# A change to a kernel

A Trainium2 kernel in raw Bass. Each change is traced through the code before it is run; then its result is given, and at the end why.

## The inputs

From the reference program:

~~~python
kernel_name = 'mk_vit_tower_cls_d1_tok_img4096_r4_efc593'
~~~

The reference program's inputs, by name, type and shape:

~~~text
x: float32 [64, 128, 64, 2]
cls_tok: float32 [1, 1, 1024]
L0_tok_log_dt: float32 [128]
L0_tok_B: float32 [128, 64, 2]
L0_tok_inv_A_real: float32 [128, 64]
L0_tok_A_imag: float32 [128, 64]
L0_attn_w_down: float32 [128, 1024]
L0_attn_b_down: float32 [128]
L0_attn_w_up: float32 [1024, 128]
L0_attn_b_up: float32 [1024]
L0_attn_gate1: float32 []
L0_attn_hy_in_w: float32 [552, 128]
L0_attn_hy_conv_w: float32 [288, 1, 7]
L0_attn_hy_conv_b: float32 [288]
L0_attn_hy_dt_bias: float32 [4]
L0_attn_hy_A_log: float32 [4]
L0_attn_hy_D: float32 [4]
L0_attn_hy_fcD_w: float32 [4, 256]
L0_attn_hy_norm_w: float32 [256]
L0_attn_hy_out_w: float32 [128, 256]
L0_ffn_base_W: float32 [1024, 1024]
L0_ffn_base_b: float32 [1024]
L0_ffn_router_W: float32 [15, 1024]
L0_ffn_router_b: float32 [15]
L0_ffn_A: float32 [8, 16, 1024]
L0_ffn_B: float32 [8, 1024, 16]
L0_ffn_expert_map: int32 [15]
~~~

## The kernel

This version passes the check below. Parts that the changes do not touch are left out, as marked.

~~~python
from contextlib import ExitStack
import numpy as np
import concourse.bass as bass
from concourse import mybir
F32 = mybir.dt.float32
F32R = mybir.dt.float32r
I32 = mybir.dt.int32
ALU = mybir.AluOpType
ACT = mybir.ActivationFunctionType
AX = mybir.AxisListType
P = 128
PI = float(np.pi)
# ... lines 13 to 18 left out
    def __init__(self, sem, per, unit=1):
        self.sem, self.per, self.unit = sem, per, unit
    def after(self, eng, n, j=None):
# ... lines 22 to 25 left out
def build(nc, x, cls_tok, log_dt, tok_B, inv_A_real, A_imag, w_down, b_down, w_up, b_up, gate1, in_w,
          conv_w, conv_b, dt_bias, A_log, hy_D, fcD_w, norm_w, out_w, base_W, base_b, router_W, router_b,
          lora_A, lora_B, expert_map, out, pairs=64):
    CS, NHT, NST, _ = x.shape
    DM, HID = w_down.shape
    KC = HID // P
    DIN = out_w.shape[1]
    NH = A_log.shape[0]
    HD = DIN // NH
    DST = (conv_w.shape[0] - DIN) // 2
    TAPS = conv_w.shape[2]
    NE, RK, _ = lora_A.shape
    NR = router_W.shape[0]
    FW = HID + P + NR + 1
# ... lines 40 to 47 stand in the diff
        def sb(name, shape, dt=F32, ctx=None):
            return (ctx or keep).enter_context(nc.sbuf_tensor(name, shape, dt))
        def sem(name):
            return keep.enter_context(nc.semaphore(name))
# ... lines 52 to 54 left out
        wu_hi = sb("wu_hi", [P, HID], F32R)
        wu_lo = sb("wu_lo", [P, HID], F32R)
# ... lines 57 to 64 stand in the diff
        earlier = sb("earlier", [P, P], F32R)
        later = sb("later", [P, P], F32R)
        m_lt = sb("m_lt", [P, CS])
        m_gt = sb("m_gt", [P, CS])
        row_sel = sb("row_sel", [P, P], F32R)
        up_bias = sb("up_bias", [P, HID], F32R)
        base_bias = sb("base_bias", [P, HID], F32R)
# ... lines 72 to 76 left out
        bdn = sb("bdn", [P, 1])
        al1 = sb("al1", [P, 1])
# ... lines 79 to 86 stand in the diff
        TCOS, TSIN = slice(32, 51), slice(51, 70)
        tables = nc.dram_tensor("tables", (NHT // 2, P, 2, NTAB), F32, kind="Internal").ap()
        T = sb("T", [P, 2, HID])
        HB = sb("HB", [P, 2, HID])
# ... lines 91 to 93 left out
        U = sb("U", [P, 2, 2, P])
        XI = sb("XI", [P, 2, P])
# ... lines 96 to 102 stand in the diff
            stage = [T[:, 0, :], T[:, 1, :], HB[:, 0, :], HB[:, 1, :], ts("st4", [P, HID])[:, :], ts("st5", [P, HID])[:, :]]
            NS = len(stage)
            inw_s = ts("inw_s", [P, 4, P])
            bc_s = ts("bc_s", [P, P])
            dt_s = ts("dt_s", [2 * NH, P])
# ... lines 108 to 111 left out
            gate = ts("gate", [P, 1])
            gt0 = ts("gt0", [P, 1])
            emap = ts("emap", [P, NR], I32)
            emf = ts("emf", [P, NR])
# ... lines 116 to 122 stand in the diff
            ai_s = ts("ai_s", [P, NST])
            ar_s = ts("ar_s", [P, NST])
            b_s = ts("b_s", [P, NST, 2])
            dup = ts("dup", [P, 4, NST, 2])
# ... lines 127 to 136 left out
            HCH = 16
# ... lines 138 to 147 left out
            def tsem(name):
                return tmp.enter_context(nc.semaphore(name))
# ... lines 150 to 154 left out
            s_bias, s_sel = tsem("s_bias"), tsem("s_sel")
# ... lines 156 to 159 left out
            loaded, count = [], [0] * NS
            for n, (kind, _) in enumerate(pieces):
# ... lines 162 to 170 stand in the diff
            for n, (kind, o) in enumerate(pieces):
                rows = NR if kind == "r" else P
                for g in range(2):
                    ks = slice(4 * g, 4 * g + 4)
                    src = [stage[n % NS][0:rows, (4 * g + k) * P:(4 * g + k + 1) * P] for k in range(4)]
# ... lines 176 to 180 left out
                    else:
                        hi, lo = (wu_hi, wu_lo) if kind == "u" else (lb_hi, lb_lo)
                        hi, lo = (w[:, 512 * g:512 * g + 512].rearrange("p (a b) -> p a b", a=4) for w in (hi, lo))
                        jobs.append((src, rows, hi, lo, 1.0, n))
# ... lines 185 to 191 stand in the diff
                def small(dst, src):
                    sp.dma_start(dst, src).then_inc(s_small, 16)
                sp.dma_start(ldt[:, :], log_dt.unsqueeze(0).broadcast_to([P, NHT])).then_inc(s_first, 16)
# ... lines 195 to 200 left out
                small(ow_s[:, :], out_w)
                small(nw[:, 0:1], norm_w[0:P].unsqueeze(1))
                small(nw[:, 1:2], norm_w[P:DIN].unsqueeze(1))
                cwr = conv_w.rearrange("c a k -> c (a k)")
# ... lines 205 to 212 stand in the diff
                small(alog[:, :], A_log.unsqueeze(0).broadcast_to([P, NH]))
                small(Dbc[:, :], hy_D.unsqueeze(0).broadcast_to([P, NH]))
                small(bdn[:, :], b_down.unsqueeze(1))
                small(gate[:, :], gate1.broadcast_to([P, 1]))
                n = pieces.index(("b", 0))
                st4 = stage[n].rearrange("p (a e r) -> p a e r", a=KC, e=NE)
                for e in range(NE):
                    sp.dma_start(st4[:, :, e, :], lora_B[e].rearrange("(a p) r -> p a r", p=P)).then_inc(s_ld[n], 16)
# ... lines 221 to 228 stand in the diff
                    sp.dma_start(tables[c * HCH // 2:(c + 1) * HCH // 2].rearrange("t f b k -> f t b k"),
                                 tab[:, c % 2, :, :].rearrange("f (t b) k -> f t b k", b=2)).then_inc(s_kept[c % 2], 16)
# ... lines 231 to 237 left out
                for k in range(2):
                    sp.wait_ge(s_kept[k], 16 * CHUNKS // 2)
            @block.gpsimd
            def _(pool):
                pool.memset(bc_s[:, :], 0.0).then_inc(s_zero, 1)
                pool.memset(cwb[:, :], 0.0).then_inc(s_zero, 1)
                pool.memset(cbb[:, :], 0.0).then_inc(s_zero, 1)
# ... lines 245 to 262 left out
                pool.iota(lst_i[:, 16:32], pattern=[[16, 16]], base=0, channel_multiplier=0).then_inc(s_consts, 1)
                for k, s in enumerate((512, 256, 768)):
# ... lines 265 to 276 stand in the diff
                pool.memset(U[:, :, :, :], 0.0)
                links = [0]
                def link(ins):
                    links[0] += 1
                    ins.then_inc(s_chain, 1)
                    pool.wait_ge(s_chain, links[0])
# ... lines 283 to 285 left out
                pool.wait_ge(s_small, 16 * NSMALL)
                link(pool.tensor_copy(emf[:, :], emap[:, :]))
                for e in range(NE):
                    pool.tensor_scalar(onehot[:, e, :], emf[:, :], float(e), None, ALU.is_equal).then_inc(s_onehot, 1)
# ... lines 290 to 297 stand in the diff
                    al, be = (v[n][:, hs].unsqueeze(2).broadcast_to([P, HCH, 16]) for n in ("al", "be"))
                    Vr, Vi, to = vre[:, c % 2], vim[:, c % 2], tab[:, c % 2]
# ... lines 300 to 307 left out
                    TT(to[:, :, TQ], to[:, :, TQ], py, ALU.subtract).then_inc(s_tab, 1)
                    pool.wait_ge(s_tab, 2 * c + 2)
            @block.tensor
            def _(pe):
# ... lines 312 to 317 left out
                pe.wait_ge(s_small, 16 * NSMALL)
# ... lines 319 to 329 left out
            def _(act):
# ... lines 331 to 334 left out
                def load(n):
# ... lines 336 to 341 left out
                    dst = st[0:NR, :] if kind == "r" else st
                    if kind == "u":
                        dst = st.rearrange("p (a d) -> p a d", a=KC)
                    act.dma_start(dst, dram[kind](o)).then_inc(s_ld[n % NS], 16)
# ... lines 346 to 350 left out
                act.activation(v["t1"][:, :], banks[7][:, P:2 * P], ACT.Exp).then_inc(s_exps, 1)
# ... lines 352 to 360 left out
                def evacuate(k, nxt):
                    src, m, dst, lo, scale, n = jobs[k]
                    act.wait_ge(s_wt, k + 1)
                    cols = banks[k % RING][:, 0:len(src) * m].rearrange("p (a b) -> p a b", b=m)
                    act.activation(dst, cols, ACT.Copy, scale=scale).then_inc(s_hi, 1)
# ... lines 366 to 382 left out
                for c in range(CHUNKS):
# ... lines 384 to 386 left out
                    else:
                        falls(c)
# ... lines 389 to 399 stand in the diff
                    for _ in range(PER_CHUNK):
                        nxt = evacuate(k, nxt)
# ... lines 402 to 406 left out
            def _(dve):
                cnt = [0]
                def link(ins):
                    cnt[0] += 1
                    ins.then_inc(s_dve, 1)
                    dve.wait_ge(s_dve, cnt[0])
# ... lines 413 to 425 left out
                for k, src in enumerate((ai_s[:, :], ar_s[:, :], b_s[:, :, 0], b_s[:, :, 1])):
                    dve.tensor_copy(dup[:, k, :, :], src.unsqueeze(2).broadcast_to([P, NST, 2])).then_inc(s_dup, 1)
# ... lines 428 to 537 left out
                def second_parts(n):
                    for k, (src, m, dst, lo, _, _) in enumerate(jobs):
# ... lines 540 to 547 left out
                        TT(lo, cols, dst.bitcast(F32), ALU.subtract).then_inc(s_lo, 1)
# ... lines 549 to 561 left out
        T2 = sb("T2", [P, HID])
        XM = sb("XM", [P, P])
        carried = nc.dram_tensor("carried", (TILES, P, HID + P), F32, kind="Internal").ap()
# ... lines 565 to 573 left out
        MV1 = sb("MV1", [P, 2])
        VE1 = sb("VE1", [P, 1])
# ... lines 576 to 592 stand in the diff
        HWS = sb("HWS", [P, 2, P], F32R)
        EX = sb("EX", [P, 2 * NH, CS])
# ... lines 595 to 620 left out
        bO = banks[0:3]
        bR = banks[2]
        SPLIT = (0, C1, C2, HID)
        RH, RL = HC, HC + P
        HT = slice(HC + FW - HID, HC + FW - HID + P)
# ... lines 626 to 636 stand in the diff
                   rt=1, sm=NSM, se=1, hw=1, trh=1, hwe=1, hwl=1, o=3, fin=4)
        S = {}
# ... lines 639 to 651 left out
        def inc(ins, name):
            ins.then_inc(S[name].sem, S[name].unit)
        def wait(eng, n, **at):
            for name, j in at.items():
                S[name].after(eng, n, j)
# ... lines 657 to 660 left out
        def v3(ap, b):
            return ap.rearrange("p (a b) -> p a b", b=b)
# ... lines 663 to 675 left out
        with nc.Block() as block:
            @block.sync
            def _(sp):
                def body(i, p):
                    if active(i, -1, CLS + 1) and not (isinstance(i, int) and not 1 < i + 1 < CLS):
                        load_x(i + 1, 1 - p)
                    if isinstance(i, int) and i == CLS:
                        wait(sp, i - 2, xh1=1)
                        wait_carry(sp, i - 2, p)
                        sp.dma_start(T[:, p, :], cls_tok[0].broadcast_to([P, HID])).then_inc(S["cls_in"].sem, 16)
                    if active(i, 5, TILES):
                        store(i - 5, 1 - p)
                    if active(i, 3, TILES):
                        src = at(carried, i - 3)
# ... lines 690 to 696 left out
                    if active(i, 0, TILES):
                        dst = at(carried, i)
# ... lines 699 to 706 left out
                def load_x(t, p):
# ... lines 708 to 711 left out
                    for b in range(2):
                        h = t * 2 + b
                        src = x[:, h, :, :].rearrange("c n r -> c (n r)") if isinstance(t, int) \
                            else x[:, bass.ds(h, 1), :, :].rearrange("c a n r -> c (a n r)")
                        sp.dma_start(XI[CS * b:CS * (b + 1), p, :], src).then_inc(x_in[p], 16)
                def store(t, p):
# ... lines 718 to 722 left out
                    for b in range(2):
                        row = t * 2 + b + 1
                        dst = out[:, row, :] if isinstance(t, int) else out[:, bass.ds(row, 1), :].rearrange("c a d -> c (a d)")
# ... lines 726 to 730 left out
            def _(pool):
                def body(i, p):
                    A, A1, D = active(i, 0, CLS), active(i, 0, TILES), active(i, 4, TILES)
                    H, G = active(i, 1, TILES + 2), active(i, 2, TILES + 2)
                    q, r, td = i - 1, i - 2, i - 4
# ... lines 736 to 794 left out
                    def root_2():
                        if D:
                            wait(pool, td, st2=4)
                            wait(pool, td - 1, xh2=1)
                            inc(pool.tensor_tensor(RS2[:, :], VE2[:, :], half_neg[:, 0:1], ALU.pow), "rs2")
                    def decays_back(part):
                        if H:
                            wait(pool, q, asp=2)
# ... lines 803 to 805 left out
                    def add_bc(s):
                        if H:
                            wait(pool, q, cbm=s)
                            if s > 1:
                                wait(pool, q, cbc=s - 1)
                            inc(pool.tensor_tensor(CB[:, :, s:CS], CB[:, :, s:CS], CM[:, s % 3, :, 0:CS - s], ALU.add), "cbc")
# ... lines 812 to 832 left out
            def _(act):
                def copy(dst, src, name, scale=1.0):
                    inc(act.activation(dst, src, ACT.Copy, scale=scale), name)
                def body(i, p):
                    A, A1 = active(i, 0, CLS), active(i, 0, TILES)
                    D, E = active(i, 4, TILES), active(i, 5, TILES)
                    H, G = active(i, 1, TILES + 2), active(i, 2, TILES + 2)
# ... lines 840 to 860 stand in the diff
                            if s > 3:
                                wait(act, q, cbc=s - 3)
                            else:
                                wait(act, q - 1, cbc=TAPS - 1)
# ... lines 865 to 876 left out
                    def norm_2():
                        if D:
                            wait(act, td, nm2=1, rs2=1, h1=2)
                            inc(act.activation(T2[:, :], HB[:, p, :], ACT.Identity, bias=NM2[:, 0:1], scale=RS2[:, 0:1]), "xh2")
                    def gated_hi():
                        if D:
                            wait(act, td, gt=1)
                            wait(act, td - 1, up=2)
# ... lines 885 to 890 left out
                    def keep_xs():
                        if G:
                            wait(act, r, trx=1)
# ... lines 894 to 905 left out
                    def exp_router():
                        if E:
                            wait(act, te, sm=2)
                            wait(act, te - 1, sm=NSM)
# ... lines 910 to 918 left out
                    def keep_y():
                        if G:
                            wait(act, r, tyn=1, mm=1)
                            wait(act, r - 1, outp=1)
                            copy(YT[:, :, :].rearrange("p a b -> p (a b)"), bZ[:, :], "yte")
                    def keep_w():
                        if E:
                            wait(act, te, trh=1)
                            wait(act, te - 1, o=3)
                            copy(HWS[:, 0, :], bR[:, HT], "hwe", scale=2.0)
                    def exp_dt():
                        if H:
                            wait(act, q, dtc=2)
# ... lines 932 to 940 stand in the diff
                            wait(act, i - 1, down=1)
                            copy(XHT[:, 4 * g:4 * g + 4, :], v3(bT[:, :], P), "xte")
                    def silu_x():
                        if H:
                            wait(act, q, conv=NCONV)
                            cx = CX[:, :, :, :].rearrange("p a b c -> p (a b c)")
                            inc(act.activation(cx, cx, ACT.Silu), "xs")
                    def silu_bc(k):
# ... lines 949 to 956 stand in the diff
                            wait(act, td - 2, o=3)
                            copy(XHI[:, p, 4 * g:4 * g + 4, :], v3(bT[:, :], P), "xhi")
                    def gelu():
                        if A1:
                            wait(act, i, down=1)
                            wait(act, i - 2, pin=3)
# ... lines 963 to 994 left out
                    keep_turned(1)
                    silu_x()
# ... lines 997 to 1002 stand in the diff
            @block.vector
            def _(dve):
                TT, TS, STT = dve.tensor_tensor, dve.tensor_scalar, dve.scalar_tensor_tensor
                def body(i, p):
                    A, A1 = active(i, 0, CLS), active(i, 0, TILES)
                    D, E = active(i, 4, TILES), active(i, 5, TILES)
                    H, G = active(i, 1, TILES + 2), active(i, 2, TILES + 2)
                    q, r, td, te = i - 1, i - 2, i - 4, i - 5
                    xd = XD[:, :, :].rearrange("p a b -> p (a b)")
                    def conv(s, c):
                        if H:
                            if s == 1:
                                wait(dve, q, conv0=2)
                            else:
                                wait(dve, q, conv=2 * (s - 2) + c + 1)
                            src = bX[:, :].rearrange("p (c g t) -> p c g t", c=2, g=4)[:, c]
# ... lines 1019 to 1021 left out
                    def softplus(j):
# ... lines 1023 to 1025 left out
                        if j > 0:
                            wait(dve, q, dtc=j)
# ... lines 1028 to 1034 stand in the diff
                            ins = STT(f["a"], f["x"], -1.0, f["x"], ALU.mult, ALU.min)
                        elif j == 2:
                            wait(dve, q, edt=1)
# ... lines 1038 to 1077 left out
                    def gram(d):
                        if G:
                            wait(dve, r, gram=1)
# ... lines 1081 to 1136 left out
                            inc(dve.tensor_copy(U[:, p, 1, :], bY[:, 0:P]), "u2")
                    def router(j):
# ... lines 1139 to 1165 left out
                        elif j == 8:
                            wait(dve, te - 1, trh=1)
                            inc(STT(HW[:, :].rearrange("p (e r) -> p e r", e=NE), bR[:, RH:RL].rearrange("p (e r) -> p e r", e=NE),
                                    RE[:, 0:1], WE[:, :].unsqueeze(2).broadcast_to([P, NE, RK]), ALU.mult, ALU.mult), "hw")
                    def stats_1(j):
                        if not A1:
                            return
                        if j < 2:
                            if isinstance(i, int) and i == CLS:
                                dve.wait_ge(S["cls_in"].sem, 16)
                            else:
                                wait(dve, i, hev=4)
# ... lines 1178 to 1191 left out
                    def gated_a():
                        if D:
                            wait(dve, td, fetched=2)
                            inc(TS(XM[:, :], XM[:, :], al1[:, 0:1], None, ALU.mult), "xms")
                    def gated_b():
                        if D:
                            wait(dve, td, xms=1)
                            wait(dve, r, outp=1)
                            wait(dve, td - 1, gth=1, gtl=1)
                            inc(STT(GT[:, :], bY[:, P:2 * P], be1[:, 0:1], XM[:, :], ALU.mult, ALU.add), "gt")
                    def residual(h):
                        if D:
# ... lines 1204 to 1210 stand in the diff
                        if j < 2:
                            wait(dve, td, h1=j + 1)
                            inc(dve.bn_stats(ST2[:, j, :], HB[:, p, HALF * j:HALF * (j + 1)]), "st2")
                        elif j == 2:
                            wait(dve, td, st2=2)
                            apart(dve)
                            inc(dve.bn_aggr(MV2[:, :], ST2[:, :, :].rearrange("p a b -> p (a b)")), "st2")
                        else:
                            wait(dve, td, st2=3)
                            inc(TS(VE2[:, :], MV2[:, 1:2], EPS, None, ALU.add), "st2")
                    def shift_2():
                        if D:
                            wait(dve, td, rs2=1)
                            wait(dve, td - 1, xh2=1)
                            inc(STT(NM2[:, :], MV2[:, 0:1], -1.0, RS2[:, 0:1], ALU.mult, ALU.mult), "nm2")
                    def split_lo(g):
                        if D:
                            wait(dve, td, xhi=g + 1)
                            wait(dve, td - 2, o=3)
                            ks = slice(4 * g, 4 * g + 4)
                            inc(TT(XLO[:, p, ks, :], v3(bT[:, :], P), XHI[:, p, ks, :].bitcast(F32), ALU.subtract), "xlo")
                    def decays_forth(part):
                        if H:
                            wait(dve, q, asp=part + 1)
# ... lines 1235 to 1237 left out
                    def split_decays(part):
                        if H:
                            if part == 0:
                                wait(dve, q, dtc=NDT)
                                wait(dve, r, rb=2, rf=2)
                                inc(dve.tensor_copy(AS[:, 0], SP16["aa"][:, :, :, :]), "asp")
                            else:
                                wait(dve, q, asp=1)
                                inc(TT(AS[:, 1], SP16["aa"][:, :, :, :], AS[:, 0].bitcast(F32), ALU.subtract), "asp")
                    def final(h):
                        if E:
                            wait(dve, te, o=h + 1)
                            if h == 2:
                                wait(dve, te, fin=1)
                            c = slice(SPLIT[h], SPLIT[h + 1])
                            inc(TT(HB[:, 1 - p, c], bO[h][:, 0:SPLIT[h + 1] - SPLIT[h]], HB[:, 1 - p, c], ALU.add), "fin")
                    def add_base():
                        if E:
                            wait(dve, te, rt=1)
# ... lines 1257 to 1333 left out
            def _(pe):
                mm, tr = pe.matmul, pe.transpose
                def body(i, p):
                    A, A1 = active(i, 0, CLS), active(i, 0, TILES)
                    D, E = active(i, 4, TILES), active(i, 5, TILES)
                    H, G = active(i, 1, TILES + 2), active(i, 2, TILES + 2)
                    q, r, td, te = i - 1, i - 2, i - 4, i - 5
# ... lines 1341 to 1347 left out
                    def route(a, b):
                        if E:
                            if a == 0:
                                wait(pe, te, xlo=2)
# ... lines 1352 to 1366 stand in the diff
                            wait(pe, te, hw=1, fin=1)
                            inc(tr(bR[:, HT], HW[:, :], ident[:, :]), "trh")
                    def lora(h):
                        if E:
                            wait(pe, te, hwl=1)
                            c = slice(SPLIT[h], SPLIT[h + 1])
                            o = bO[h][:, 0:SPLIT[h + 1] - SPLIT[h]]
                            mm(o, HWS[:, 0, :], lb_hi[:, c], start=(h == 2), stop=False)
                            mm(o, HWS[:, 1, :], lb_hi[:, c], start=False, stop=False)
# ... lines 1376 to 1391 stand in the diff
                                wait(pe, td, xh2=1)
                                bT_free(TURN_D)
                            else:
                                wait(pe, td, xlo=1)
# ... lines 1396 to 1408 left out
                    def bT_free(user):
                        if user == TURN_D:
                            wait(pe, min(i, CLS) if isinstance(i, int) else i, xte=2)
# ... lines 1412 to 1418 stand in the diff
                            wait(pe, min(i - 1, CLS) if isinstance(i, int) else i - 1, xte=2)
                    def s4d(b):
                        if A:
                            if b == 0:
                                wait(pe, i, xtc=1, wsum=1, wi=2, vsum=1)
                            else:
                                wait(pe, i, hev=2)
# ... lines 1426 to 1429 left out
                    def down():
                        if A1:
# ... lines 1432 to 1437 stand in the diff
                    def turn_x():
                        if A:
                            wait_x(pe, i, p)
                            wait(pe, i, xswap=1)
                            wait(pe, i - 1, gelu=1)
# ... lines 1443 to 1451 left out
                    def project_bc():
                        if H:
                            wait(pe, min(q, TILES - 1) if isinstance(i, int) else q, gelu=1)
# ... lines 1455 to 1469 stand in the diff
                        wait(pe, r - 1, u2=1)
                    def turn_xs():
                        if G:
                            wait(pe, r, xs=1, conv=NCONV)
                            for a in range(2):
                                for c in range(2):
                                    ins = tr(bX[:, (2 * a + c) * P:(2 * a + c + 1) * P],
                                             CX[:, c, 2 * a:2 * a + 2, :].rearrange("p g t -> p (g t)"), ident[:, :])
# ... lines 1478 to 1484 stand in the diff
                                       CX[:, c, 2 * a:2 * a + 2, :].rearrange("p g t -> p (g t)"),
# ... lines 1486 to 1493 stand in the diff
                        if G:
                            wait(pe, r, rf=2, rb=2, sz=1)
# ... lines 1496 to 1501 left out
                    def mix():
                        if G:
                            wait(pe, r, mm=1, xse=1)
# ... lines 1505 to 1520 left out
                    def project_out():
                        if G:
                            wait(pe, r, yte=1, g4=2, dd=1)
                            yt = YT[:, :, :].rearrange("p a b -> p (a b)")
                            for c in range(2):
                                ins = mm(bY[:, 0:256], owT[:, c, :], yt[:, 256 * c:256 * (c + 1)], start=(c == 0), stop=(c == 1))
                            inc(ins, "outp")
                    grams()
# ... lines 1529 to 1534 stand in the diff
                    bases(1, 1, 2)
                    route(1, 2)
# ... lines 1537 to 1549 left out
                    turn_y()
                    bases(0, 4, 5)
# ... lines 1552 to 1563 stand in the diff
                    bases(1, 5, 6)
                    turn_h()
# ... lines 1566 to 1574 left out
                UP, TURN_A, TURN_D = range(3)
# ... lines 1576 to 1598 left out
~~~

## The check

Each version is built for the chip and then run in the instruction-level simulator with its race detector on. The run must end, and the outputs must be finite and agree with the reference within bounds. A version can fail by a data race, a semaphore race, a deadlock, NaN or inf, wrong values, a read of memory that it has not written, or a refusal by the build. The simulator fills memory that was never written with NaN and refuses most reads of bytes that still belong to an earlier tile.

## Change 1, to the kernel above

~~~diff
--- before.py
+++ after.py
@@ -40,8 +40,8 @@
     HALF = HID // 2
     C1, C2 = 392, 784
     HC = HID - C2
-    BCP = 48
-    BIAS_ROWS, BIAS_LO = 64, 32
+    BCP = 64
+    LOW, HIGH = slice(0, 64), slice(64, P)
     TILES = pairs + 1
     CLS = pairs
     with ExitStack() as keep:
@@ -57,8 +57,8 @@
         lb_hi = sb("lb_hi", [P, HID], F32R)
         lb_lo = sb("lb_lo", [P, HID], F32R)
         wx = sb("wx", [P, DIN])
-        wbc = sb("wbc", [P, BCP + 2 * NH])
-        wz = sb("wz", [P, DIN])
+        wbc = sb("wbc", [P, BCP])
+        wz = sb("wz", [P, DIN + 2 * NH])
         fcT = sb("fcT", [P, 2, NH])
         owT = sb("owT", [P, 2, DM])
         ident = sb("ident", [P, P])
@@ -79,8 +79,8 @@
         be1 = sb("be1", [P, 1])
         cw = sb("cw", [P, 2, TAPS])
         cb = sb("cb", [P, 2])
-        cwb = sb("cwb", [BCP, TAPS])
-        cbb = sb("cbb", [BCP, 1])
+        cwb = sb("cwb", [P, TAPS])
+        cbb = sb("cbb", [P, 1])
         half_neg = sb("half_neg", [P, 2])
         TP, TQ, TJR, TJI = slice(0, 16), slice(16, 32), slice(32, 48), slice(51, 67)
         TSR, TSI, NTAB = slice(48, 51), slice(67, 70), 70
@@ -96,7 +96,9 @@
         TB = sb("TB", [P, 2, 2, NTAB])
         x_in = [sem("x_in_even"), sem("x_in_odd")]
         s_kept = [sem(f"s_kept{i}") for i in range(2)]
-        banks = [keep.enter_context(nc.psum_tensor(f"bank{i}", [P, 512], F32)) for i in range(8)]
+        banks = [keep.enter_context(nc.psum_tensor(f"bank{i}", [P, 512], F32)) for i in range(5)]
+        bXYZ = keep.enter_context(nc.psum_tensor("bXYZ", [P, 1536], F32))
+        banks += [bXYZ[:, 512 * k:512 * (k + 1)] for k in range(3)]
         with ExitStack() as tmp:
             def ts(name, shape, dt=F32):
                 return sb(name, shape, dt, tmp)
@@ -116,7 +118,7 @@
             half_pi = ts("half_pi", [P, 1])
             omt = ts("omt", [P, NHT])
             ones = ts("ones", [P, P])
-            bias_s = ts("bias_s", [BIAS_ROWS, 2, HID])
+            bias_s = ts("bias_s", [P, 2, HID])
             earlier0 = ts("earlier0", [P, P])
             later0 = ts("later0", [P, P])
             evm = ts("evm", [P, NST])
@@ -162,9 +164,9 @@
                 count[n % NS] += 16 * (NE if kind == "b" else 1)
                 loaded.append(count[n % NS])
             jobs = [([inw_s[:, 2, :], inw_s[:, 3, :]], P, wx[:, :].rearrange("p (a b) -> p a b", a=2), None, 1.0, -1),
-                    ([inw_s[:, 0, :], inw_s[:, 1, :]], P, wz[:, :].rearrange("p (a b) -> p a b", a=2), None, 1.0, -1),
+                    ([inw_s[:, 0, :], inw_s[:, 1, :]], P, wz[:, 0:DIN].rearrange("p (a b) -> p a b", a=2), None, 1.0, -1),
                     ([bc_s[0:BCP, :]], BCP, wbc[:, 0:BCP].unsqueeze(1), None, 1.0, -1),
-                    ([dt_s[:, :]], 2 * NH, wbc[:, BCP:BCP + 2 * NH].unsqueeze(1), None, 1.0, -1),
+                    ([dt_s[:, :]], 2 * NH, wz[:, DIN:DIN + 2 * NH].unsqueeze(1), None, 1.0, -1),
                     ([fc_s[:, 0:P], fc_s[:, P:DIN]], NH, fcT[:, :, :], None, 1.0, -1),
                     ([ow_s[:, 0:P]], P, owT[:, 0:1, :], None, nw[:, 0:1], -1),
                     ([ow_s[:, P:DIN]], P, owT[:, 1:2, :], None, nw[:, 1:2], -1)]
@@ -185,7 +187,7 @@
             splits = np.cumsum([j[3] is not None for j in jobs]).tolist()
             last_job = {j[5]: k for k, j in enumerate(jobs)}
             RING, SMALL_JOBS, PER_CHUNK = 4, 7, 3
-            NSMALL, CHUNKS = 25, NHT // HCH
+            NSMALL, CHUNKS = 29, NHT // HCH
             block = tmp.enter_context(nc.Block())
             @block.sync
             def _(sp):
@@ -205,8 +207,8 @@
                 for c in range(2):
                     small(cw[:, c, :], cwr[c * P:(c + 1) * P, :])
                     small(cb[:, c:c + 1], conv_b[c * P:(c + 1) * P].unsqueeze(1))
-                small(bias_s[:, 0, :], b_up.unsqueeze(0).broadcast_to([BIAS_ROWS, HID]))
-                small(bias_s[:, 1, :], base_b.unsqueeze(0).broadcast_to([BIAS_ROWS, HID]))
+                small(bias_s[:, 0, :], b_up.unsqueeze(0).broadcast_to([P, HID]))
+                small(bias_s[:, 1, :], base_b.unsqueeze(0).broadcast_to([P, HID]))
                 small(rbias[:, :], router_b.unsqueeze(0).broadcast_to([P, NR]))
                 small(emap[:, :], expert_map.unsqueeze(0).broadcast_to([P, NR]))
                 small(dtb[:, :], dt_bias.unsqueeze(0).broadcast_to([P, NH]))
@@ -221,8 +223,9 @@
                 sp.wait_ge(s_zero, 3)
                 for k in range(2):
                     small(bc_s[32 * k:32 * k + DST, :], in_w[2 * DIN + DST * k:2 * DIN + DST * (k + 1), :])
-                    small(cwb[32 * k:32 * k + DST, :], cwr[DIN + DST * k:DIN + DST * (k + 1), :])
-                    small(cbb[32 * k:32 * k + DST, :], conv_b[DIN + DST * k:DIN + DST * (k + 1)].unsqueeze(1))
+                    for r0 in (32 * k, 64 + 32 * k):
+                        small(cwb[r0:r0 + DST, :], cwr[DIN + DST * k:DIN + DST * (k + 1), :])
+                        small(cbb[r0:r0 + DST, :], conv_b[DIN + DST * k:DIN + DST * (k + 1)].unsqueeze(1))
                 for c in range(CHUNKS):
                     sp.wait_ge(s_tab, 2 * c + 2)
                     sp.wait_ge(s_vals, 4 * c + 4)
@@ -265,12 +268,10 @@
                     pool.iota(lst_i[:, 32 + k:33 + k], pattern=[[1, 1]], base=s,
                               channel_multiplier=0).then_inc(s_consts, 1)
                 pool.memset(row_sel[:, :].bitcast(F32), 0.0).then_inc(s_sel, 1)
-                pool.memset(up_bias[:, :].bitcast(F32), 0.0).then_inc(s_sel, 1)
-                pool.memset(base_bias[:, :].bitcast(F32), 0.0).then_inc(s_sel, 1)
-                pool.wait_ge(s_sel, 3)
-                for k, row in enumerate((0, BIAS_LO)):
+                pool.wait_ge(s_sel, 1)
+                for k, row in enumerate((0, 32, 64, 96)):
                     pool.memset(row_sel[row:row + 1, :].bitcast(F32), 1.0).then_inc(s_sel, 1)
-                    pool.wait_ge(s_sel, 4 + k)
+                    pool.wait_ge(s_sel, 2 + k)
                 pool.memset(half_neg[:, :], -0.5)
                 pool.memset(GF[:, :, :], 0.0)
                 pool.memset(GB[:, :, :], 0.0)
@@ -290,8 +291,8 @@
                 pool.wait_ge(s_onehot, NE)
                 pool.wait_ge(s_bias, 2)
                 for k, dst in enumerate((up_bias, base_bias)):
-                    lo = slice(BIAS_LO, BIAS_ROWS)
-                    link(TT(dst[lo, :], bias_s[lo, k, :], dst[lo, :].bitcast(F32), ALU.subtract))
+                    for lo in (slice(32, 64), slice(96, P)):
+                        link(TT(dst[lo, :], bias_s[lo, k, :], dst[lo, :].bitcast(F32), ALU.subtract))
                 pool.wait_ge(s_albe, 1)
                 for c in range(CHUNKS):
                     hs = slice(c * HCH, (c + 1) * HCH)
@@ -389,11 +390,10 @@
                         waves(c)
                     if c == 0:
                         act.wait_ge(s_small, 16 * NSMALL)
-                        act.wait_ge(s_sel, 3)
                         act.activation(alog[:, :], alog[:, :], ACT.Exp).then_inc(s_exps, 1)
                         act.activation(gt0[:, :], gate[:, :], ACT.Exp, scale=-1.0).then_inc(s_exps, 1)
-                        act.activation(up_bias[0:BIAS_ROWS, :], bias_s[:, 0, :], ACT.Copy).then_inc(s_bias, 1)
-                        act.activation(base_bias[0:BIAS_ROWS, :], bias_s[:, 1, :], ACT.Copy).then_inc(s_bias, 1)
+                        act.activation(up_bias[:, :], bias_s[:, 0, :], ACT.Copy).then_inc(s_bias, 1)
+                        act.activation(base_bias[:, :], bias_s[:, 1, :], ACT.Copy).then_inc(s_bias, 1)
                         while k < SMALL_JOBS:
                             nxt = evacuate(k, nxt)
                             k += 1
@@ -576,17 +576,17 @@
         RS1 = sb("RS1", [P, 1])
         SD1 = sb("SD1", [P, 1])
         CX = sb("CX", [P, 2, 4, CS])
-        CB = sb("CB", [BCP, 4, CS])
+        CB = sb("CB", [P, 2, CS])
         XS = sb("XS", [P, 2 * 4 * CS])
-        BT = sb("BT", [DST, 4 * CS])
-        CT = sb("CT", [DST, 4 * CS])
+        BT = sb("BT", [P, 2 * CS])
+        CT = sb("CT", [P, 2 * CS])
         SZ = sb("SZ", [P, 512])
         SQ = sb("SQ", [P, 256])
         RF = sb("RF", [P, 2, 2 * NH, CS], F32R)
         RB = sb("RB", [P, 2, 2 * NH, CS], F32R)
         AS = sb("AS", [P, 2, 2, 2, NH], F32R)
-        CR = sb("CR", [BCP, 4, CS])
-        CM = sb("CM", [BCP, 3, 4, CS])
+        CR = sb("CR", [P, 2, CS])
+        CM = sb("CM", [P, 3, 2, CS])
         NM1 = sb("NM1", [P, 1])
         NM2 = sb("NM2", [P, 1])
         GTS = sb("GTS", [P, 2, P], F32R)
@@ -626,11 +626,13 @@
         bK = banks[3]
         bT = banks[4]
         bX, bY, bZ = banks[5], banks[6], banks[7]
-        FC0 = 4 * CS + 16
+        FC0 = 2 * CS
+        ZW, Z0 = DIN + 2 * NH, 512 - CS * 4 - 2 * NH
+        zd = bXYZ[:, 512 + Z0:512 + Z0 + 2 * ZW].rearrange("p (a k) -> p a k", k=ZW)
         NCONV, NDT, NSM = 2 * (TAPS - 1), 13, 8
         per = dict(cls_in=(1, 16), xswap=1, xt=1, xtc=1, wr=1, wi=2, wsum=1, v1=1, v2=1, vsum=1,
                    km=2, hev=4, st1=4, rs1=1, sd1=1, nm1=1, xh1=1, tt=1, tr1=2, xte=2, down=1, gelu=1,
-                   pin=3, xms=1, conv0=4, conv=NCONV, cbm=TAPS - 1, cbc=TAPS - 1, dtc=NDT, asp=2, edt=1, xs=3, sz=1, trx=1, gram=1, xse=1,
+                   pin=3, xms=1, conv0=4, conv=NCONV, cbm=TAPS - 1, cbc=TAPS - 1, dtc=NDT, asp=2, edt=1, xs=4, sz=1, trx=1, gram=1, xse=1,
                    rf=2, rb=2, seg=1, ex=1, g4=2, dd=1, nf=1, nb=1, ns=1, mm=1, xd=1, yy=1, y1=1, yz=1, sq=2,
                    ms=1, rs=1, yn=2, tyn=1, yte=1, outp=1, u2=1, gt=1, gth=1, gtl=1,
                    fetched=(2, 16), up=2, h1=2, st2=4, rs2=1, nm2=1, xh2=1, tr2=2, xhi=2, xlo=2,
@@ -840,21 +842,21 @@
                     q, r, td, te = i - 1, i - 2, i - 4, i - 5
                     def conv_first(c):
                         if H:
-                            wait(act, q, pin=1 if c < 2 else 2)
+                            wait(act, q, pin=1 if c < 2 else 3)
                             wait(act, q - 1, trx=1, gram=1)
                             if c < 2:
                                 src = bX[:, :].rearrange("p (c g t) -> p c g t", c=2, g=4)[:, c]
                                 inc(act.activation(CX[:, c], src, ACT.Identity, bias=cb[:, c:c + 1],
                                                    scale=cw[:, c, TAPS - 1:TAPS]), "conv0")
                             else:
-                                src = bY[0:BCP, 0:256].rearrange("p (g t) -> p g t", g=4)
+                                src = bY[:, 0:2 * CS].rearrange("p (g t) -> p g t", g=2)
                                 inc(act.activation(CB[:, :, :], src, ACT.Identity, bias=cbb[:, 0:1],
                                                    scale=cwb[:, TAPS - 1:TAPS]), "conv0")
                     def keep_bc():
                         if H:
-                            wait(act, q, pin=2)
+                            wait(act, q, pin=3)
                             wait(act, q - 1, cbm=TAPS - 1)
-                            copy(CR[:, :, :], bY[0:BCP, 0:256].rearrange("p (g t) -> p g t", g=4), "conv0")
+                            copy(CR[:, :, :], bY[:, 0:2 * CS].rearrange("p (g t) -> p g t", g=2), "conv0")
                     def scale_bc(s):
                         if H:
                             wait(act, q, conv0=4)
@@ -932,9 +934,9 @@
                             inc(act.activation(SP16["u"][:, :, :, :], SP16["a"][:, :, :, :], ACT.Exp), "edt")
                     def silu_z():
                         if H:
-                            wait(act, q, pin=3)
+                            wait(act, q, pin=3, dtc=1)
                             wait(act, r, yz=1)
-                            inc(act.activation(SZ[:, :], bZ[:, :], ACT.Silu), "sz")
+                            inc(act.activation(v3(SZ[:, :], DIN), zd[:, :, 0:DIN], ACT.Silu), "sz")
                     def keep_turned(g):
                         if A1:
                             wait(act, i, tr1=g + 1)
@@ -949,8 +951,13 @@
                         if H:
                             wait(act, q, cbc=TAPS - 1)
                             wait(act, r, gram=1)
-                            n = slice(32 * k, 32 * k + DST)
-                            inc(act.activation((BT, CT)[k][:, :], CB[n, :, :].rearrange("p b c -> p (b c)"), ACT.Silu), "xs")
+                            cb_ = CB[:, :, :].rearrange("p b c -> p (b c)")
+                            if k == 0:
+                                ins = act.activation(BT[:, :], cb_, ACT.Silu)
+                            else:
+                                n = 64 * (k - 1)
+                                ins = act.activation(CT[n:n + DST, :], cb_[n + 32:n + 32 + DST, :], ACT.Silu)
+                            inc(ins, "xs")
                     def split_hi(g):
                         if D:
                             wait(act, td, tr2=g + 1)
@@ -997,6 +1004,7 @@
                     split_hi(0)
                     silu_bc(0)
                     silu_bc(1)
+                    silu_bc(2)
                     split_hi(1)
                     gelu()
                 iterations(act, body)
@@ -1028,7 +1036,7 @@
                         if j == 0:
                             wait(dve, q, conv0=4)
                             wait(dve, q - 1, nb=1)
-                            ins = TT(f["x"], bY[:, 256:272].rearrange("p (a d h) -> p d a h", a=2, d=2),
+                            ins = TT(f["x"], zd[:, :, DIN:ZW].rearrange("p a (d h) -> p d a h", d=2),
                                      dtb[:, :].unsqueeze(1).unsqueeze(1).broadcast_to([P, 2, 2, NH]), ALU.add)
                         elif j == 1:
                             wait(dve, q - 1, edt=1)
@@ -1204,7 +1212,7 @@
                             wait(dve, td, up=h + 1, fetched=2)
                             wait_stored(dve, td - 2, p)
                             c = slice(HALF * h, HALF * (h + 1))
-                            inc(TT(HB[:, p, c], bT[:, :], T2[:, c], ALU.add), "h1")
+                            inc(TT(HB[:, p, c], (bT, bK)[h][:, :], T2[:, c], ALU.add), "h1")
                     def stats_2(j):
                         if not D:
                             return
@@ -1352,15 +1360,18 @@
                                 wait(pe, te - 1, hwl=1, fin=4)
                             ins = ffn(C2, FW, bR, range(a, b))
                             if a == 0:
-                                mm(bR[:, 0:HC], row_sel[:, :], base_bias[:, C2:HID], start=False, stop=False)
+                                mm(bR[:, 0:HC], row_sel[LOW, :], base_bias[LOW, C2:HID], start=False, stop=False)
                             if b == KC:
                                 inc(ins, "rt")
+                    def bias_base():
+                        if E:
+                            wait(pe, te - 1, fin=3)
+                            for h, half in enumerate((LOW, HIGH)):
+                                mm(bO[h][:, 0:C1], row_sel[half, :], base_bias[half, C1 * h:C1 * (h + 1)], start=True, stop=False)
                     def bases(h, a, b):
                         if E:
                             if a == 0:
                                 wait(pe, te, xlo=2)
-                                wait(pe, te - 1, fin=h + 2)
-                                mm(bO[h][:, 0:C1], row_sel[:, :], base_bias[:, C1 * h:C1 * (h + 1)], start=True, stop=False)
                             ffn(C1 * h, C1 * (h + 1), bO[h], range(a, b))
                     def turn_h():
                         if E:
@@ -1376,16 +1387,22 @@
                             inc(mm(o, HWS[:, 0, :], lb_lo[:, c], start=False, stop=True), "o")
                     def up(h):
                         if D:
-                            if h == 0:
-                                wait(pe, td, gtl=1)
-                                bT_free(UP)
+                            wait(pe, td, gtl=1)
+                            c, bU = slice(HALF * h, HALF * (h + 1)), (bT, bK)[h]
+                            mm(bU[:, :], GTS[:, 0, :], wu_hi[:, c], start=False, stop=False)
+                            mm(bU[:, :], GTS[:, 1, :], wu_hi[:, c], start=False, stop=False)
+                            inc(mm(bU[:, :], GTS[:, 0, :], wu_lo[:, c], start=False, stop=True), "up")
+                    def bias_up():
+                        if D:
+                            bT_free(UP)
+                            if A:
+                                wait(pe, i, hev=4)
                             else:
-                                wait(pe, td, h1=1)
-                            c = slice(HALF * h, HALF * (h + 1))
-                            mm(bT[:, :], row_sel[:, :], up_bias[:, c], start=True, stop=False)
-                            mm(bT[:, :], GTS[:, 0, :], wu_hi[:, c], start=False, stop=False)
-                            mm(bT[:, :], GTS[:, 1, :], wu_hi[:, c], start=False, stop=False)
-                            inc(mm(bT[:, :], GTS[:, 0, :], wu_lo[:, c], start=False, stop=True), "up")
+                                wait(pe, min(i - 1, CLS), gelu=1)
+                            wait(pe, td - 1, h1=2)
+                            for h, half in enumerate((LOW, HIGH)):
+                                mm((bT, bK)[h][:, :], row_sel[half, :], up_bias[half, HALF * h:HALF * (h + 1)],
+                                   start=True, stop=False)
                     def turn_d(g):
                         if D:
                             if g == 0:
@@ -1412,7 +1429,7 @@
                             wait(pe, td, h1=2)
                         elif user == TURN_A:
                             if D:
-                                wait(pe, td, h1=2)
+                                wait(pe, td, h1=1)
                             wait(pe, td - 1, xlo=2)
                         else:
                             wait(pe, td - 1, xlo=2)
@@ -1432,6 +1449,8 @@
                             wait(pe, i, xte=2)
                             if A:
                                 wait(pe, i, hev=4)
+                            if D:
+                                wait(pe, td, h1=2)
                             for k in range(KC):
                                 ins = mm(bK[:, 0:P], wdT[:, k, :], XHT[:, k, :], start=(k == 0), stop=(k == KC - 1))
                             inc(ins, "down")
@@ -1455,15 +1474,15 @@
                             wait(pe, r, u2=1)
                             wait(pe, td, gt=1)
                             for a in range(2):
-                                mm(bY[:, 256 + 8 * a:264 + 8 * a], U[:, 1 - p, a, :], wbc[:, BCP:BCP + 2 * NH],
-                                   start=True, stop=True)
-                            inc(mm(bY[0:BCP, 0:256], wbc[:, 0:BCP], u, start=True, stop=True), "pin")
+                                ins = mm(bY[BCP * a:BCP * (a + 1), 0:2 * CS], wbc[:, :], U[:, 1 - p, a, :], start=True, stop=True)
+                            inc(ins, "pin")
                     def project_z():
                         if H:
                             u_ready()
-                            wait(pe, r, yte=1)
+                            wait(pe, r, yte=1, u2=1)
+                            wait(pe, td, gt=1)
                             for a in range(2):
-                                ins = mm(bZ[:, 256 * a:256 * (a + 1)], U[:, 1 - p, a, :], wz[:, :], start=True, stop=True)
+                                ins = mm(zd[:, a, :], U[:, 1 - p, a, :], wz[:, :], start=True, stop=True)
                             inc(ins, "pin")
                     def u_ready():
                         wait(pe, min(q, TILES - 1) if isinstance(i, int) else q, gelu=1)
@@ -1478,7 +1497,7 @@
                             inc(ins, "trx")
                     def grams():
                         if G:
-                            wait(pe, r, dtc=1, xs=3, conv=NCONV)
+                            wait(pe, r, dtc=1, xs=4, conv=NCONV, sz=1)
                             for a in range(2):
                                 for c in range(2):
                                     mm(bY[:, FC0 + NH * a:FC0 + NH * (a + 1)],
@@ -1486,8 +1505,8 @@
                                        fcT[:, c, :], start=(c == 0), stop=(c == 1))
                             for a in range(2):
                                 for b in range(2):
-                                    c = slice(P * a + CS * b, P * a + CS * (b + 1))
-                                    ins = mm(bY[CS * b:CS * (b + 1), CS * a:CS * (a + 1)], BT[:, c], CT[:, c],
+                                    n, c = slice(64 * a, 64 * a + DST), slice(CS * b, CS * (b + 1))
+                                    ins = mm(bY[CS * b:CS * (b + 1), CS * a:CS * (a + 1)], BT[n, c], CT[n, c],
                                              start=True, stop=True)
                             inc(ins, "gram")
                     def decay_sums():
@@ -1529,6 +1548,7 @@
                     turn_xs()
                     decay_sums()
                     turn_x()
+                    bias_base()
                     bases(0, 0, 1)
                     route(0, 1)
                     bases(1, 0, 1)
@@ -1552,12 +1572,13 @@
                     bases(1, 2, 3)
                     project_out()
                     bases(0, 5, 6)
+                    project_z()
                     project_bc()
+                    bias_up()
                     up(0)
                     bases(1, 3, 4)
                     bases(0, 6, 7)
                     up(1)
-                    project_z()
                     bases(1, 4, 5)
                     turn_a(0)
                     bases(0, 7, 8)
~~~

### Trace

1. Hunks in order.
   - Constants: `BCP` 64, `LOW`/`HIGH`.
   - Weights: dt columns move from `wbc` to `wz`; `cwb`/`cbb` get 128 rows.
   - PSUM: banks 5 to 7 become slices of `bXYZ`.
   - Setup: `bias_s` on all partitions, jobs 1 and 3, `NSMALL` 29, four `row_sel` rows, pool lo rows in two blocks, ACT bias copies over all rows without `s_sel`.
   - Tiles `CB`, `BT`, `CT`, `CR`, `CM` take a new layout.
   - `FC0`, `zd` and `xs=4` are set.
   - ACT: `conv_first`, `keep_bc`, `silu_z`, three `silu_bc`.
   - DVE: `softplus(0)` and `residual` sources.
   - PE: `bias_base`, `bias_up`, `up(1)` into `bK`, `bT_free`, `down`, `project_bc`, `project_z` moved earlier, `grams`.

2. Space. PSUM is 5 banks plus 1536 fp32 (6 KiB, 3 banks), which is 8. In SBUF `wbc` grows by 8 floats and `wz` by 8, while `CB`, `CR`, `CM`, `BT` and `CT` halve per partition. More rows cost nothing per partition. Space falls.

3. `zd` arithmetic. The old dt slice `256 + 8*a` gives 2*NH = 8, and `bX` viewed as c=2, g=4, t=CS over 512 gives CS = 64. So ZW = 264, Z0 = 512-256-8 = 248, and `zd` covers bXYZ columns 760 to 1287. Block a=0 is 760..1023 (bank 6, local 248..511); a=1 is 1024..1287 (bank 7, local 0..263). Each matmul output stays in one bank, as the Trainium skill requires. The ACT and DVE reads span two banks, which the skill's errata notes allow for reads.

4. Setup counts. Small DMAs in the k loop were 2*3 = 6 and are now 2*(1+4) = 10, so 25+4 = 29 agrees. Rows outside the loaded ones are zero from the three `s_zero` memsets; `bc_s` rows 48..63 are zero too, so `wbc[:, 48:64]` is written by job 2 with zeros. `dt_s` goes to `wz[:, 256:264]`, which `project_z` reads under that name.

5. Bias setup. `row_sel`: memset gives `s_sel` 1, then the k-th row gives 2+k, up to 5; waits match. Is the dropped `act.wait_ge(s_sel, 3)` needed? It ordered the ACT copy after the bias memsets, and these are gone. ACT writes all 128 rows; the pool waits `s_bias` 2 and then subtracts in place on rows 32..63 and 96..127. Rows 0 and 64 hold the rounded high part, 32 and 96 the rest. Each 64-row half therefore sums high plus low, and all unselected rows are finite times zero.

6. `project_bc`. Output `bY[64a:64a+64, 0:128]`, lhsT `wbc` [128,64], rhs [128,128]. Both have `start=True` on different quadrants, so nothing is lost. Data of z at 248..511 in bank 6 keeps its bytes: the skill says `first_mm` clears bits, not data, and z is no longer accumulating.

7. The pin order, with x first, becomes x 1, z 2, bc 3. `conv_first(2)` and `keep_bc` now wait `pin=3`, so they read after bc. `silu_z` at `pin=3` also follows z.

8. Does `project_z` overwrite live data in `bY`? `project_out` writes 0..255, overlapping 248..255, and `u2` and `gt` read them. `project_z` waits `u2=1` for r and `gt=1` for td. Bank 7 is covered by `yte=1`. In the other direction, the next iteration's `grams` waits `dtc=1, xs=4, sz=1` before writing bank 6, and `decay_sums` waits `sz=1`. Both directions close.

9. ACT against DVE on banks 6 and 7. `softplus(0)` waits `conv0=4`, which ends ACT's reads of `bY`; `silu_z` waits `dtc=1`, which ends the DVE read. Could `silu_z` be queued ahead of `keep_bc` and deadlock? The ACT call list there is left out. z formerly came last of the three projections, so a later position is natural, but no printed line settles it.

10. B and C layout. `CB` rows 64a+0..15 are B, 64a+32..47 are C. `BT` copies all rows; `silu_bc(1)` moves 32..47 to 0..15 and `silu_bc(2)` 96..111 to 64..79. `grams` reads `BT[n, c]` and `CT[n, c]` with n = 64a..64a+15, all written. The three calls plus `silu_x` make `xs` 4, and `grams` waits all four; `turn_xs` needs only the first.

11. `FC0` = 128, columns 128..135, clear of the gram block 0..127. `project_out` overwrites them only after `g4=2, dd=1`. The reader lines are left out.

12. Row tiles in `grams`: a=0 uses array rows at 0, a=1 rows at 64, both into bank 6. The skill warns that different row tiles must not write one bank × quadrant at once. The issue order is (a0,b0), (a0,b1), (a1,b0), (a1,b1): the adjacent pair that changes row tile writes quadrants 2-3 and then 0-1. The pair sharing quadrants 0-1 has one whole matmul between its members, and the skill says matmuls start and complete in program order. That makes overlap unlikely but is not a semaphore; a residual risk. The two bias pairs go to different banks (0/1 and 4/3).

13. `bias_up`. For bT, `bT_free(UP)`. For bK: `hev=4` when A, else `gelu` of min(i-1, CLS). First trip with D, i=4: hev of tile 4. Middle trips have A true. i=64: A false, gelu 63. i=65 on: gelu 64. The previous `residual(1)` is covered by `td - 1, h1=2`. Is `hev=4` reachable? s4d must precede `turn_a(0)`, whose input follows `hev`, and no s4d appears in the printed run from `project_out` to `turn_a(0)`; so it is issued earlier on PE. The engine that evacuates it is left out.

14. `up` adds into both banks with `start=False`; between `bias_up` and `up(1)` only `bases` into banks 1 and 0 run. `residual` reads bT then bK. `turn_a` needs bT only, hence `h1=1`; `down` writes bK and gains `h1=2`; `turn_d` keeps `h1=2`. s4d of the next tile follows `down` on PE, so it is also after `residual(1)`. Removing `up(1)`'s `h1=1` is sound, as it no longer shares bT.

15. `bias_base` waits `te - 1, fin=3`, the stronger of the old `fin=2` and `fin=3`; `bases` keeps `xlo=2`. `route`'s wait for `fin=4` stays. Bias columns are 0..391 with LOW, 392..783 with HIGH, as before.

16. Weighing. No printed line yields a fault. Riskiest is z sharing bank 6 with the bc, gram and out results; `wait(pe, r, yte=1, u2=1)`, the `gt` wait and `sz=1` in `grams` close it. Remaining doubts are the unseen ACT order behind `dtc=1` and `hev=4`, and the row tiles in `grams`. The forecast is a pass.

Verdict before the run: it passes the check (chance of passing: 75 in 100).

### Result

The version failed with a data race.

~~~text
PsumBankConflict: PSUM bank conflict (core 0): PE WRITE(bXYZ) and the earlier PE WRITE(bXYZ) both use PSUM bank 6, partitions 0-31, and nothing orders them: the earlier instruction is PE instruction #173 and engine PE is only synchronized with PE instructions through #160. PSUM collision: two Tensor Engine matmuls from different row tiles (stationary operands at SBUF partitions 0 and 64, tiling mode 32x64) write the same PSUM bank quadrant (partitions 0-63 and 0-63) without ordering. The PE array runs different row tiles of one tiling mode concurrently; on trn2 this is NRT error 1004 (PSUM_COLLISION) at 4 or more fp32 columns per matmul and silently wrong sums at 1-2 columns.
Prior Instruction I-7259 :  PE Matmult out=[dt.float32@bXYZ_set+512:[[1536, 64], [1, 64]]] in=[dt.float32@CT_set:[[128, 16], [1, 64]], dt.float32@BT_set:[[128, 16], [1, 64]]] start_tensor_calc=True stop_tensor_calc=True tile_size=(32, 64) tile_position=(0, 0) 
Current Instruction I-7261 :  PE Matmult out=[dt.float32@bXYZ_set+576:[[1536, 64], [1, 64]]] in=[dt.float32@CT_set+8192:[[128, 16], [1, 64]], dt.float32@BT_set+8192:[[128, 16], [1, 64]]] start_tensor_calc=True stop_tensor_calc=True tile_size=(32, 64) tile_position=(64, 0) 
~~~

## Trying a fix

Step 12 found this pair and left it as a residual risk. I-7259 is `grams` a=0, b=0 at tile (0, 0); I-7261 is a=1, b=0 at (64, 0), both on bank 6. PE is synchronized only through #160; program order supplies no wait, which this repair adds.

~~~diff
--- before.py
+++ after.py
@@ -633,5 +633,5 @@
         per = dict(cls_in=(1, 16), xswap=1, xt=1, xtc=1, wr=1, wi=2, wsum=1, v1=1, v2=1, vsum=1,
                    km=2, hev=4, st1=4, rs1=1, sd1=1, nm1=1, xh1=1, tt=1, tr1=2, xte=2, down=1, gelu=1,
-                   pin=3, xms=1, conv0=4, conv=NCONV, cbm=TAPS - 1, cbc=TAPS - 1, dtc=NDT, asp=2, edt=1, xs=4, sz=1, trx=1, gram=1, xse=1,
+                   pin=3, xms=1, conv0=4, conv=NCONV, cbm=TAPS - 1, cbc=TAPS - 1, dtc=NDT, asp=2, edt=1, xs=4, sz=1, trx=1, gram0=1, gram=1, xse=1,
                    rf=2, rb=2, seg=1, ex=1, g4=2, dd=1, nf=1, nb=1, ns=1, mm=1, xd=1, yy=1, y1=1, yz=1, sq=2,
                    ms=1, rs=1, yn=2, tyn=1, yte=1, outp=1, u2=1, gt=1, gth=1, gtl=1,
@@ -1509,4 +1509,7 @@
                                     ins = mm(bY[CS * b:CS * (b + 1), CS * a:CS * (a + 1)], BT[n, c], CT[n, c],
                                              start=True, stop=True)
+                                if a == 0:
+                                    inc(ins, "gram0")
+                                    wait(pe, r, gram0=1)
                             inc(ins, "gram")
                     def decay_sums():
~~~

The last a=0 matmul raises `gram0`, and PE waits for it before a=1, so both quadrant pairs are ordered. The wait needs only work already issued, so it cannot deadlock. `gram` keeps its count of one for every reader. The new name likely gets its semaphore from `per` in left-out lines. The bias halves write different banks. A fault hidden behind this one, around the moved `project_z` or the `hev=4` wait, is the main risk. Chance of passing: 80 in 100.

The patched version passed the check.

The run confirms that one wait between a=0 and a=1 removes the reported conflict and that no further fault shows in the simulator; the patched version was not run on a chip. It also bears out the guess that left-out lines build `gram0` from `per`. The patch cures the fault: it orders both quadrant pairs. It gives up the overlap of the a=0 and a=1 matmuls and keeps the whole of the change.

## Why change 1 failed

The deciding rule stands in the message and on the Trainium skill's PSUM page: matmuls from different row tiles of one tiling mode must not access one bank and quadrant at the same time, and software must order them. Before the change `BT` and `CT` were `[DST, 4 * CS]`, all starting at partition 0, so the B and C matmuls of `grams` had a single row tile. A chip is exposed too: these matmuls have 64 columns, well above the count at which the skill measured the error.

The trace in hindsight. The forecast of a pass was wrong. Step 12 reached the very pair and then called it a "residual risk", because program order of starts and ends was taken to make overlap unlikely. The skill's TensorE page says that matmuls in different row tiles run concurrently, with starts about 4 ns apart while each is still streaming, so one matmul in between protects nothing. Step 12 cited the PSUM warning and did not apply it. The printed `wait(pe, r, dtc=1, xs=4, conv=NCONV, sz=1)` stands before all the matmuls and nothing separated a=0 from a=1, so the pair was unordered on every pass through `grams`; the patched version puts its wait exactly there. Step 16's "No printed line yields a fault" falls with it. Step 10 had noted rows 64 to 79 but judged only whether they were written. Step 12 also passed over the second pair, (a0,b1) and (a1,b1) on quadrants 2-3, which was exposed in the same way. Step 14's "only `bases`" leaves out `up(0)`, which also runs between `bias_up` and `up(1)`; it adds into `bT` alone, so nothing there is lost.

To carry over. When a change moves matmul operands to another start partition with a contraction of 64 rows or fewer, or moves the outputs of such matmuls, list each group's row tile, bank and quadrants; two row tiles of one tiling mode on one bank and quadrant need an order by a wait or an explicit drain, which PE issue order does not give.
